# A change to a kernel

A Trainium2 kernel in Tile for eight cores. Each change is traced through the code before it is run; then its result is given, and at the end why.

## The inputs

From the reference program:

~~~python
kernel_name = 'mk_conv_seq_d1_conv_nchw256_4bc06a'
_drawn_inputs = setup_float32
def setup_float32(seed: int = 0):
    np.random.seed(seed)
    _w = jnp.asarray
    def _rec_inputs():
        import jax
        import jax.numpy as jnp
        _gk = jax.random.key(0)
        x = 7.22e-05 + 1 * jax.random.normal(jax.random.fold_in(_gk, 1), (32, 256, 32, 32), jnp.float32)
        return x
    x = _rec_inputs()
    def _L0_conv_setup():
        import jax, jax.numpy as jnp
        import numpy as np
        T_FRAME = 8
        BN_EPS = 1e-05
        def _conv1x1(x_flat, w, b):
            return jnp.einsum('oc,ncp->nop', w, x_flat) + b[None, :, None]
        key = jax.random.key(0)
        ks = jax.random.split(key, 9)
        N, C, H, W = (32, 256, 32, 32)
        scale = 1.0 / np.sqrt(C)
        return {'x': jax.random.normal(ks[0], (N, C, H, W), dtype=jnp.float32), 'w1': jax.random.normal(ks[1], (C, C), dtype=jnp.float32) * scale, 'b1': jax.random.normal(ks[2], (C,), dtype=jnp.float32) * 0.01, 'w2': jax.random.normal(ks[3], (C, C), dtype=jnp.float32) * scale, 'b2': jax.random.normal(ks[4], (C,), dtype=jnp.float32) * 0.01, 'w0': jax.random.normal(ks[5], (C, C), dtype=jnp.float32) * scale, 'b0': jax.random.normal(ks[6], (C,), dtype=jnp.float32) * 0.01, 'gamma': jax.random.normal(ks[7], (C,), dtype=jnp.float32) * 0.1 + 1.0, 'beta': jax.random.normal(ks[8], (C,), dtype=jnp.float32) * 0.01}
    _L0_conv_all = _L0_conv_setup()
    _L0_conv_in = {k: v for k, v in _L0_conv_all.items() if k in ('w1', 'b1', 'w2', 'b2', 'w0', 'b0', 'gamma', 'beta', )}
    del _L0_conv_all
    return {
        "x": x,
        "L0_conv_w1": _L0_conv_in["w1"],
        "L0_conv_b1": _L0_conv_in["b1"],
        "L0_conv_w2": _L0_conv_in["w2"],
        "L0_conv_b2": _L0_conv_in["b2"],
        "L0_conv_w0": _L0_conv_in["w0"],
        "L0_conv_b0": _L0_conv_in["b0"],
        "L0_conv_gamma": _L0_conv_in["gamma"],
        "L0_conv_beta": _L0_conv_in["beta"],
    }
def setup_float32(seed=0):
    import zlib
    import numpy as np
    out = dict(_drawn_inputs(seed))
    spreads = {}
    factors = {'L0_conv_b1': 8.0, 'L0_conv_b2': 8.0, 'L0_conv_b0': 8.0, 'L0_conv_beta': 8.0}
    for name, (base, spread) in spreads.items():
        noise = np.random.default_rng([zlib.crc32(name.encode()), seed]).standard_normal(out[name].shape)
        drawn = base * np.exp(spread * noise) if base else spread * noise
        out[name] = jnp.asarray(drawn.astype(out[name].dtype))
    for name, factor in factors.items():
        out[name] = (out[name] * factor).astype(out[name].dtype)
    return out
def setup_inputs():
    return {k: jnp.asarray(v).astype(jnp.bfloat16) for k, v in setup_float32(0).items()}
~~~

## The kernel

This version passes the check below.

~~~python
import contextlib
from concourse import bass, mybir
from concourse.libnrt import PhysicalAddress, logical_to_physical_core_id
from concourse.kernels.custom_comms.operand import get_peer_info
from concourse.masks import make_identity
BF = mybir.dt.bfloat16
F32 = mybir.dt.float32
F32R = mybir.dt.float32r
ET = mybir.EngineType
ACT = mybir.ActivationFunctionType
ALU = mybir.AluOpType
AX = mybir.AxisListType
P = 128
T = 8
NTOT = 32 * 1024
EPS = 1e-5
GROUP = [list(range(8))]
def input_shard_spec():
    return {"x": (("core_a", "core_b"), None, None, None)}
def route_to_rank0(arm):
    lg0 = arm.logical - arm.logical % 8
    p0 = PhysicalAddress.from_phys(
        logical_to_physical_core_id(lg0, arm.node_id_4, trn_type="TRN2"), node_id=arm.node_id_4)
    return get_peer_info(arm.pa, p0)
def kernel(tc, ins, outs):
    nc = tc.nc
    with contextlib.ExitStack() as es:
        es.enter_context(tc.manual_schedule(engines={ET.PE, ET.Activation, ET.DVE, ET.SP}))
        body(tc, nc, ins, outs, es)
def body(tc, nc, ins, outs, es):
    out = outs[0]
    x = ins["x"]
    xv = x.rearrange("f (c p) y z -> f p c (y z)", p=P)
    keep = es.enter_context(tc.sbuf_pool(name="keep", bufs=1))
    ps = es.enter_context(tc.psum_pool(name="ps", bufs=1))
    pr = tc.sbuf_pool(name="pr", bufs=1, side="right")
    prE = pr.__enter__()
    pss = tc.psum_pool(name="pss", bufs=1, side="right")
    psS = pss.__enter__()
    psx = [tc.psum_pool(name="ps0", bufs=1)]
    psx.append(psx[0].__enter__())
    def S_tile(name):
        return psS.tile([P, 2, 512], F32, name=name, tag="S", bufs=2)
    def S3_tile(name):
        return psx[1].tile([P, 2, 512], F32, name=name, tag="S3", bufs=1)
    def u_tile(name, dt=F32, n=512):
        return ps.tile([P, n], dt, name=name, tag="u", bufs=2)
    turn = [0]
    def c_tile(name, n=512):
        turn[0] += 1
        if (turn[0] - 1) % 4 < 2:
            return u_tile(name, n=n)
        return psx[1].tile([P, n], F32, name=name, tag="x", bufs=2)
    w1 = keep.tile([P, 2, 256], BF, name="w1")
    w2 = keep.tile([P, 2, 256], BF, name="w2")
    nc.sync.dma_start(out=w2[:], in_=ins["L0_conv_w2"].rearrange("(o p) c -> p o c", p=P))
    pid = nc.sync.partition_id()
    h = pid % 2
    w0 = keep.tile([P, 2, 256], BF, name="w0")
    xin = keep.tile([P, 2, T, 1024], BF, name="xin")
    vb = keep.tile([2, P], BF, name="vb")
    vecs = keep.tile([4, P], BF, name="vecs")
    def load_half(f, other, eng, h):
        start = 512 - h * 512 if other else h * 512
        eng.dma_start(out=xin[:, :, f, other * 512:(other + 1) * 512], in_=xv[f][:, :, bass.ds(start, 512)])
    def load_x(f):
        load_half(f, 0, nc.sync, h)
        load_half(f, 1, nc.sync, h)
    def row(nm):
        return ins[nm].rearrange("(o p) -> o p", p=P)
    nc.scalar.dma_start(out=w1[:], in_=ins["L0_conv_w1"].rearrange("(o p) c -> p o c", p=P))
    load_x(0)
    nc.sync.dma_start(out=w0[:], in_=ins["L0_conv_w0"].rearrange("(o p) c -> p o c", p=P))
    nc.scalar.dma_start(out=vb[:], in_=row("L0_conv_b1"))
    nc.gpsimd.dma_start(out=vecs[0:2, :], in_=row("L0_conv_gamma"))
    nc.gpsimd.dma_start(out=vecs[2:4, :], in_=row("L0_conv_beta"))
    w0T = keep.tile([P, 2, 256], BF, name="w0T")
    ident = keep.tile([P, P], BF, name="ident")
    make_identity(nc, ident[:])
    p1 = tc.sbuf_pool(name="p1", bufs=1)
    p1e = p1.__enter__()
    junk = p1e.tile([P, 512], BF, name="junk")
    nc.vector.memset(junk[:], 0.0)
    warm = S3_tile("warm")
    def warm_pe(n):
        for _ in range(n):
            nc.tensor.matmul(warm[:, 0, :], lhsT=junk[:, 0:P], rhs=junk[:], start=True, stop=True)
    warm_pe(5)
    z = keep.tile([P, 2, T, 512], BF, name="z")
    stat = keep.tile([P, 2, 2, T], F32, name="stat")
    nc.gpsimd.memset(stat[:], 0.0)
    pkt = [keep.tile([P, 3, 2], F32, name=f"pkt{hf}") for hf in range(2)]
    nmax = keep.tile([P, 28], F32, name="nmax")
    Lsum = keep.tile([P, 28], F32, name="Lsum")
    Rall = keep.tile([P, 28], F32, name="Rall")
    ones = keep.tile([P, 1], BF, name="ones")
    nc.gpsimd.memset(ones[:], 1.0)
    scr = keep.tile([P, 2], F32, name="scr")
    epst = keep.tile([P, 1], F32, name="epst")
    nc.gpsimd.memset(epst[:], EPS)
    load_x(1)
    load_x(2)
    ha = nc.scalar.partition_id() % 2
    for o in range(2):
        nc.sync.dma_start_transpose(out=w0T[:, :, o * P:(o + 1) * P], in_=w0[:, o, :])
    m_sb = keep.tile([P, 2, 256], BF, name="m_sb")
    r_sb = keep.tile([P, 2], F32, name="r_sb")
    vcol = keep.tile([P, 4], F32, name="vcol")
    b1c = keep.tile([P, 2], BF, name="b1c")
    attn = [(0, 0)] + [(t - 1, t - 2) for t in range(2, T)]
    a_of = [0, 0] + list(range(1, 7))
    qs, ETs, VT = {}, {}, {}
    late = []
    def q_mm1(i, half, kh, bank, t=slice(0, 512)):
        nc.tensor.matmul(bank, lhsT=m_sb[:, kh, half * P:(half + 1) * P], rhs=xin[:, kh, attn[i][0], t],
                         start=kh == 0, stop=kh == 1)
    def q_mm(i, half, bank):
        for kh in range(2):
            q_mm1(i, half, kh, bank)
    def do_q0():
        q_tiles(0)
        ta, tb = slice(0, P), slice(P, 512)
        qa = [u_tile(f"q0a{half}", n=P)[:] for half in range(2)]
        qb = [S3_tile("q0b0")[:, 0, 0:384], S_tile("q0b1")[:, 0, 0:384]]
        q_mm1(0, 0, 0, qa[0], ta)
        q_mm1(0, 0, 0, qb[0], tb)
        q_mm1(0, 1, 0, qa[1], ta)
        q_mm1(0, 0, 1, qa[0], ta)
        q_mm1(0, 1, 1, qa[1], ta)
        q_mm1(0, 1, 0, qb[1], tb)
        q_mm1(0, 0, 1, qb[0], tb)
        q_mm1(0, 1, 1, qb[1], tb)
        for t, q in ((ta, qa), (tb, qb)):
            nc.vector.tensor_scalar(qs[0][:, 0, t], q[0], r_sb[:, 0:1], None, ALU.add)
            nc.scalar.activation(qs[0][:, 1, t], q[1], ACT.Identity, bias=r_sb[:, 1:2])
    def q_tiles(i):
        qs[i] = p1e.tile([P, 2, 512], BF, name=f"q{i}", tag="q", bufs=3)
        ETs[i] = (prE if i else keep).tile([P, 8, 512], BF, name=f"ET{i}")
    def q_half(i, half):
        if half == 0:
            q_tiles(i)
        bank = c_tile(f"qp{i}_{half}")
        q_mm(i, half, bank[:])
        if half:
            nc.scalar.activation(qs[i][:, half, :], bank[:], ACT.Identity, bias=r_sb[:, half:half + 1])
        else:
            nc.vector.tensor_scalar(qs[i][:, half, :], bank[:], r_sb[:, half:half + 1], None, ALU.add)
    def do_q(i, banks, on_act=False):
        q_tiles(i)
        for half in range(2):
            q_mm(i, half, banks[half])
        if on_act:
            nc.scalar.activation(qs[i][:, 0, :], banks[0], ACT.Identity, bias=r_sb[:, 0:1])
        else:
            nc.vector.tensor_scalar(qs[i][:, 0, :], banks[0], r_sb[:, 0:1], None, ALU.add)
        nc.scalar.activation(qs[i][:, 1, :], banks[1], ACT.Identity, bias=r_sb[:, 1:2])
    def flush():
        while late:
            late.pop(0)()
    def do_S(i, tb, tile=S_tile, between=None):
        f2 = attn[i][1]
        sp = tile(f"sp{i}_{tb}")
        k = i * 4 + tb
        for kh in range(2):
            for n in range(2):
                nc.tensor.matmul(sp[:, n, :], lhsT=qs[i][:, kh, tb * P:(tb + 1) * P],
                                 rhs=xin[:, kh, f2, n * 512:(n + 1) * 512], start=kh == 0, stop=kh == 1)
        nc.vector.tensor_reduce(nmax[:, k:k + 1], sp[:], AX.XY, ALU.max, negate=True)
        if between:
            between()
        flush()
        E = prE.tile([P, 1024], BF, name=f"E{i}_{tb}", tag="E", bufs=6)
        nc.scalar.activation(E[:], sp[:].rearrange("p n t -> p (n t)"), ACT.Exp, bias=nmax[:, k:k + 1],
                             accum_out=Lsum[:, k:k + 1])
        def norm():
            nc.vector.reciprocal(Rall[:, k:k + 1], Lsum[:, k:k + 1])
            if k < 26:
                nc.gpsimd.tensor_scalar(E[:], E[:], Rall[:, k:k + 1], 1.0, ALU.mult, ALU.mult)
            else:
                nc.vector.tensor_scalar(E[:], E[:], Rall[:, k:k + 1], None, ALU.mult)
            nc.sync.dma_start_transpose(out=ETs[i][:, :, tb * P:(tb + 1) * P], in_=E[:])
        late.append(norm)
    def V_part(hf, f, kh, bank):
        if kh == 0:
            own = hf == 1 or f == T - 1
            VT[hf, f] = (keep if own else p1e).tile([P, 8, P], BF, name=f"VT{hf}_{f}",
                                                    tag=("VTl" if f == T - 1 else "VT1") if own else "VT0",
                                                    bufs=(1 if f == T - 1 else 3) if own else 7)
        for j in range(4):
            t = slice((kh * 4 + j) * P, (kh * 4 + j + 1) * P)
            for c in range(2):
                nc.tensor.matmul(bank[:, j * P:(j + 1) * P], lhsT=xin[:, c, f, t],
                                 rhs=w0T[:, c, hf * P:(hf + 1) * P], start=c == 0, stop=c == 1)
        def evac(act=kh == 1):
            dst = VT[hf, f][:, kh * 4:(kh + 1) * 4, :].rearrange("p j o -> p (j o)")
            if act:
                nc.scalar.copy(dst, bank)
            else:
                nc.vector.tensor_copy(dst, bank)
        return evac
    zps = {}
    def z_mm(hf, f, bank, js, t=slice(0, 512)):
        for j in js:
            nc.tensor.matmul(bank, lhsT=VT[hf, f][:, j, :], rhs=ETs[a_of[f]][:, j, t], start=j == 0, stop=j == 7)
    def z_stats(hf, f, bank, t=slice(0, 512), sums=None, later=False):
        s = [stat[:, hf, k, f:f + 1] for k in range(2)] if sums is None else sums
        n = t.stop - t.start
        sq = keep.tile([P, n], BF, name=f"sq{hf}_{f}_{n}", tag=f"sq{n}", bufs=1)
        nc.vector.tensor_scalar(z[:, hf, f, t], bank, 1.0, None, ALU.mult, ALU.add, accum_out=s[0])
        def square():
            return nc.scalar.activation(sq[:], bank, ACT.Square, scale=NTOT ** 0.5, accum_out=s[1])
        return square if later else square()
    rows = [slice(0, 384), slice(384, 512)]
    def z_last(hf):
        f = order[hf][-1]
        later = []
        for th in range(2):
            bank = c_tile(f"zl{hf}_{th}", n=rows[th].stop - rows[th].start)[:]
            z_mm(hf, f, bank, range(8), rows[th])
            k = [pkt[hf][:, 1 + th, i:i + 1] for i in range(2)]
            if th == 0:
                later.append(z_stats(hf, f, bank, rows[th], k, True))
                nc.vector.tensor_reduce(pkt[hf][:, 0, 0:1], stat[:, hf, 0], AX.X, ALU.add)
                nc.vector.tensor_reduce(pkt[hf][:, 0, 1:2], stat[:, hf, 1], AX.X, ALU.add)
            else:
                nc.scalar.activation(sqb[:], bank, ACT.Square, scale=NTOT ** 0.5, accum_out=k[1])
                nc.vector.tensor_scalar(z[:, hf, f, rows[th]], bank, 1.0, None, ALU.mult, ALU.add, accum_out=k[0])
        return later[0]()
    sqb = keep.tile([P, P], BF, name="sqb")
    order = [list(range(T)), [2, 3, 4, 5, 6, 7, 0, 1]]
    first = {}
    def prep_first(hf):
        first[hf] = zg, xb = [keep.tile([P, 3, 512], BF, name=f"{n}{hf}", tag=n, bufs=1) for n in ("zg", "xb")]
        f = order[hf][0]
        eng = nc.vector if hf else nc.gpsimd
        eng.tensor_scalar(zg[:], z[:, hf, f:f + 3, :], vcol[:, hf:hf + 1], 1.0, ALU.mult, ALU.mult)
        eng.tensor_scalar(xb[:], xin[:, hf, f:f + 3, 0:512], vcol[:, 2 + hf:3 + hf], 1.0, ALU.add, ALU.mult)
    vp = u_tile("vp", BF, 1024)
    nc.tensor.transpose(vp[:, 0:2], vb[:], ident[0:2, 0:2])
    nc.vector.tensor_copy(b1c[:], vp[:, 0:2])
    mp = [S_tile(f"mp{mh}") for mh in range(2)]
    for mh in range(2):
        for oh in range(2):
            nc.tensor.matmul(mp[mh][:, 0, 0:256], lhsT=w1[:, oh, mh * P:(mh + 1) * P], rhs=w2[:, oh, :],
                             start=oh == 0, stop=oh == 1)
    nc.vector.tensor_scalar(m_sb[:, 0, :], mp[0][:, 0, 0:256], 1.0 / 16, None, ALU.mult)
    nc.scalar.activation(m_sb[:, 1, :], mp[1][:, 0, 0:256], ACT.Identity, scale=1.0 / 16)
    rp = u_tile("rp")
    for mh in range(2):
        for oh in range(2):
            nc.tensor.matmul(rp[:, mh:mh + 1], lhsT=w2[:, oh, mh * P:(mh + 1) * P], rhs=b1c[:, oh:oh + 1],
                             start=oh == 0, stop=oh == 1)
    nc.vector.tensor_scalar(r_sb[:], rp[:, 0:2], 1.0 / 16, None, ALU.mult)
    do_q0()
    def prep_vecs():
        wp = c_tile("wp")[:].bitcast(BF)
        nc.tensor.transpose(wp[:, 0:4], vecs[:], ident[0:4, 0:4])
        nc.scalar.copy(vcol[:], wp[:, 0:4])
    do_S(0, 0, S_tile)
    def q1():
        flush()
        do_q(1, [u_tile("q1a")[:], u_tile("q1b")[:]])
    do_S(0, 1, S_tile, between=q1)
    load_half(3, 0, nc.sync, h)
    do_S(0, 2, S3_tile)
    load_half(3, 1, nc.sync, h)
    do_S(0, 3, S_tile)
    do_q(2, [u_tile("q2a")[:], u_tile("q2b")[:]])
    do_S(1, 0, S_tile)
    do_S(1, 1, S3_tile)
    psx[0].__exit__(None, None, None)
    psx[:] = [tc.psum_pool(name="ps1", bufs=1)]
    psx.append(psx[0].__enter__())
    def V0(f):
        def part(kh):
            bank = c_tile(f"v0_{f}_{kh}")[:]
            V_part(0, f, kh, bank)()
        return [lambda: part(0), lambda: part(1)]
    def q(i):
        return [lambda: q_half(i, 0), lambda: q_half(i, 1)]
    def z0(f):
        def first():
            zps[f] = c_tile(f"z0_{f}")[:]
            z_mm(0, f, zps[f], range(4))
        def second():
            z_mm(0, f, zps[f], range(4, 8))
            z_stats(0, f, zps[f])
        return [first], [second]
    zz = [z0(f) for f in range(T - 1)]
    work = [V0(0), [prep_vecs] + V0(1), zz[0][0], zz[0][1], q(3), zz[1][0], zz[1][1], q(4), V0(2), zz[2][0], zz[2][1],
            q(5), V0(3), zz[3][0], zz[3][1], q(6), V0(4), V0(5)[:1], zz[4][0], V0(5)[1:], zz[4][1], V0(6)[:1]]
    for u in range(6, 28):
        for w in work[u - 6]:
            w()
        do_S(u // 4, u % 4)
        if u % 4 in (2, 3) and u < 20:
            load_half(u // 4 + 3, u % 4 - 2, nc.scalar, ha)
    for w in V0(6)[1:] + V0(7):
        w()
    flush()
    nc.scalar.activation(scr[:, 0:1], ones[:], ACT.Sqrt)
    for f in (5, 6):
        for w in zz[f][0] + zz[f][1]:
            w()
    prep_first(0)
    pss.__exit__(None, None, None)
    psy = es.enter_context(tc.psum_pool(name="psy", bufs=1, side="right"))
    def y_tile(name, n=512):
        return psy.tile([P, n], F32, name=name, tag="y", bufs=4)
    p1.__exit__(None, None, None)
    tail = es.enter_context(tc.sbuf_pool(name="tail", bufs=1))
    recv = [tail.tile([P, 8 - 1, T, 512], BF, name="recv0")]
    gath = [keep.tile([P, 24, 2], F32, name=f"gath{hf}") for hf in range(2)]
    z_last(0)
    def V1(f):
        return [V_part(1, f, kh, y_tile(f"v1_{f}_{kh}")[:]) for kh in range(2)]
    def z1(f):
        bank = c_tile(f"z1_{f}")[:]
        z_mm(1, f, bank, range(8))
        return lambda later=False: z_stats(1, f, bank, later=later)
    sm = [keep.tile([P, 10], F32, name=f"sm{hf}") for hf in range(2)]
    def chain(hf):
        st, nvar, rstd, a, b, mg, nb = sm[hf][:, 0:2], *(sm[hf][:, 2 + i:3 + i] for i in range(6))
        g, be = vcol[:, hf:hf + 1], vcol[:, 2 + hf:3 + hf]
        zg, xb = first[hf]
        zo = [z[:, hf, f, :] for f in order[hf][0:3]]
        nc.vector.tensor_reduce(st, gath[hf][:].rearrange("p r k -> p k r"), AX.X, ALU.add)
        nc.vector.scalar_tensor_tensor(nvar, st[:, 0:1], st[:, 0:1], st[:, 1:2], ALU.mult, ALU.subtract)
        nc.vector.scalar_tensor_tensor(mg, st[:, 0:1], 1.0 / NTOT, g, ALU.mult, ALU.mult)
        nc.vector.tensor_scalar(nvar, nvar, 0.0, None, ALU.min)
        nc.scalar.activation(rstd, nvar, ACT.Sqrt, scale=-1.0 / (NTOT * NTOT), bias=epst[:])
        for k in range(2):
            nc.vector.tensor_scalar(zg[:, k, :], zg[:, k, :], mg, None, ALU.subtract)
        nc.vector.reciprocal(rstd, rstd)
        nc.scalar.activation(zg[:, 1, :], zg[:, 1, :], ACT.Identity, scale=rstd)
        nc.vector.scalar_tensor_tensor(nb, mg, -1.0, rstd, ALU.mult, ALU.mult)
        nc.vector.scalar_tensor_tensor(zo[0], zg[:, 0, :], rstd, xb[:, 0, :], ALU.mult, ALU.add)
        nc.scalar.activation(zg[:, 2, :], zg[:, 2, :], ACT.Identity, bias=nb, scale=rstd)
        nc.vector.tensor_tensor(a, g, rstd, ALU.mult)
        nc.vector.tensor_tensor(zo[1], zg[:, 1, :], xb[:, 1, :], ALU.add)
        nc.vector.tensor_tensor(b, nb, be, ALU.add)
        f = order[hf][3]
        nc.vector.tensor_tensor(zo[2], zg[:, 2, :], xb[:, 2, :], ALU.add)
        nc.vector.tensor_scalar(z[:, hf, f, :], z[:, hf, f, :], a, b, ALU.mult, ALU.add)
        add_x(hf, f)
        return a, b
    def add_x(hf, f):
        nc.vector.tensor_tensor(z[:, hf, f, :], z[:, hf, f, :], xin[:, hf, f, 0:512], ALU.add)
    def scale_z(hf, f, a, b):
        nc.scalar.activation(z[:, hf, f, :], z[:, hf, f, :], ACT.Identity, bias=b, scale=a)
    ov = out.rearrange("(v t) (h p) y x -> v h p t (y x)", v=4, h=2)
    n_sem = 16
    def broadcast(cc, sems, hf):
        inc = cc.remote_dma_broadcast_einops(gath[hf][:].rearrange("p (r a) k -> p r (a k)", a=3),
                                             pkt[hf][:].rearrange("p a k -> p (a k)"), remote_sem=sems[n_sem - 1],
                                             repeat="R p f -> S p R f")
        cc.wait_inc(sems[n_sem - 1], inc, acquire=[gath[hf][:]])
    pairs = [[slice(o[2 * k], o[2 * k] + 2) for k in range(4)] for o in order]
    def halves(p):
        return [slice(p.start, p.start + 1), slice(p.start + 1, p.stop)]
    def stores(cc, sems, hf, hold=None):
        parts = halves(pairs[hf][0]) + pairs[hf][1:]
        for arm in tc.SwitchCoreId([ET.Pool, ET.SP], n=256):
            r = arm.logical % 8
            if r == 0:
                cc.wait_entry_barrier(synchronizes=[])
                def send(dst, src):
                    return nc.sync.dma_start(out=dst, in_=src)
                def store(s, fs, hf=hf):
                    src = recv[hf][:, s - 1, fs] if s else z[:, hf, fs]
                    return send(ov[s // 2, hf][:, fs, (s % 2) * 512:(s % 2) * 512 + 512], src)
                def store2(s, fs):
                    if hf == 0 and fs is parts[-1]:
                        if s == 2:
                            store(2, fs)
                        return
                    if fs.stop - fs.start > 1:
                        store(s, fs)
                        store(s + 1, fs)
                    else:
                        send(ov[s // 2, hf][:, fs.start].rearrange("p (r a) -> p r a", r=2),
                             recv[hf][:, s - 1:s + 1, fs.start])
                own = halves(pairs[hf][0]) + halves(pairs[hf][1])
                if hf:
                    for s in range(3, 8):
                        one = store(s, pairs[0][-1], 0)
                        if s == 3:
                            tc.add_manual_dep(one.ins, hold.ins.name, mybir.DependencyInfo(
                                mybir.DependencyClass.Sync, mybir.DependencyReason.DATA), reason="behind the sums")
                        if s > 5:
                            store(0, own.pop(0))
                for fs in own:
                    store(0, fs)
                for k, fs in enumerate(parts):
                    cc.wait_inc(sems[k], 16 * 3, acquire=[recv[hf][:, 0:3, fs]])
                    store(1, fs)
                    store2(2, fs)
                    for s in (4, 6):
                        cc.wait_inc(sems[s // 2 * 5 - 5 + k], 8 * 2, acquire=[recv[hf][:, s - 1:s + 1, fs]])
                        store2(s, fs)
                    if k == 1:
                        store(0, parts[3])
                        store(0, parts[4])
            else:
                i = route_to_rank0(arm)
                for k, fs in enumerate(parts):
                    cc.remote_dma(recv[hf][:, r - 1, fs], z[:, hf, fs], remote_sem=sems[max(r // 2 - 1, 0) * 5 + k],
                                  pid=i.peer_pid, routing_id=i.peer_routing_id, dma_engine_mask=i.peer_dma_mask)
    o1 = order[1]
    with tc.collective(replica_groups=GROUP, shared_outs=[gath[0][:]] + [recv[0][:]], sems=2 * n_sem) as cc:
        broadcast(cc, cc.sems[n_sem:], 0)
        for ev in V1(o1[0]):
            ev()
        v1, s0, v2 = V1(o1[1]), z1(o1[0]), V1(o1[2])
        v1[0](True)
        a, b = chain(0)
        v1[1](True)
        s1, v3 = z1(o1[1]), V1(o1[3])
        for f in range(4, T):
            scale_z(0, f, a, b)
        v2[0](False)
        add_x(0, 4)
        v2[1](False)
        add_x(0, 5)
        s0 = s0(True)
        add_x(0, 6)
        v3[0](False)
        add_x(0, 7)
        s0()
        v3[1]()
        s1()
        stores(cc, cc.sems[n_sem:], 0)
    for k in range(2, T - 2):
        z1(o1[k])()
        for ev in V1(o1[k + 2]):
            ev()
    prep_first(1)
    pr.__exit__(None, None, None)
    tail1 = es.enter_context(tc.sbuf_pool(name="tail1", bufs=1, side="right"))
    recv.append(tail1.tile([P, 8 - 1, T, 512], BF, name="recv1"))
    with tc.collective(replica_groups=GROUP, shared_outs=[gath[1][:]] + [recv[1][:]], sems=n_sem, stream=1) as cc:
        z1(o1[T - 2])()
        hold = z_last(1)
        broadcast(cc, cc.sems, 1)
        a, b = chain(1)
        for f in o1[4:]:
            scale_z(1, f, a, b)
            add_x(1, f)
        stores(cc, cc.sems, 1, hold)
    psx[0].__exit__(None, None, None)
~~~

## The check

Each version is built for the chip and then run in the instruction-level simulator with its race detector on. The run must end, and the outputs must be finite and agree with the reference within bounds. A version can fail by a data race, a semaphore race, a deadlock, NaN or inf, wrong values, a read of memory that it has not written, or a refusal by the build. The simulator fills memory that was never written with NaN and refuses most reads of bytes that still belong to an earlier tile. Tile gives a tile its slot at its first write; tiles of one tag take their slots in the order in which the code first writes them, while other ready work may be reordered; a deadlock over slots is found when the kernel is built. The race detector takes semaphore waits and drains, with what follows from them, as order. Queue order serves between TensorE's matmuls and transposes, except in the row-tile case below; on another engine it does not order a compute instruction's write after an earlier compute instruction's read, whatever the distance. It also counts as data races, when nothing orders them, two engines on one PSUM bank and 32-partition quadrant, reads included; two matmuls from different row tiles of one tiling mode into one bank and quadrant; and two Pool instructions in which different Q7 cores both read or both write the same 16 partitions, the cores being counted from each operand's start partition. A wait on an engine's compute instruction covers its earlier compute instructions. Most reads of SBUF or PSUM bytes last written under another tensor's name are refused, padding included.

## Change 1, to the kernel above

~~~diff
--- before.py
+++ after.py
@@ -17,11 +17,11 @@
 GROUP = [list(range(8))]
 def input_shard_spec():
     return {"x": (("core_a", "core_b"), None, None, None)}
-def route_to_rank0(arm):
-    lg0 = arm.logical - arm.logical % 8
-    p0 = PhysicalAddress.from_phys(
-        logical_to_physical_core_id(lg0, arm.node_id_4, trn_type="TRN2"), node_id=arm.node_id_4)
-    return get_peer_info(arm.pa, p0)
+def route(arm, r):
+    there = arm.logical - arm.logical % 8 + r
+    p = PhysicalAddress.from_phys(
+        logical_to_physical_core_id(there, arm.node_id_4, trn_type="TRN2"), node_id=arm.node_id_4)
+    return get_peer_info(arm.pa, p)
 def kernel(tc, ins, outs):
     nc = tc.nc
     with contextlib.ExitStack() as es:
@@ -134,7 +134,7 @@
             nc.vector.tensor_scalar(qs[0][:, 0, t], q[0], r_sb[:, 0:1], None, ALU.add)
             nc.scalar.activation(qs[0][:, 1, t], q[1], ACT.Identity, bias=r_sb[:, 1:2])
     def q_tiles(i):
-        qs[i] = p1e.tile([P, 2, 512], BF, name=f"q{i}", tag="q", bufs=3)
+        qs[i] = p1e.tile([P, 2, 512], BF, name=f"q{i}", tag="q", bufs=5)
         ETs[i] = (prE if i else keep).tile([P, 8, 512], BF, name=f"ET{i}")
     def q_half(i, half):
         if half == 0:
@@ -169,7 +169,7 @@
         if between:
             between()
         flush()
-        E = prE.tile([P, 1024], BF, name=f"E{i}_{tb}", tag="E", bufs=6)
+        E = prE.tile([P, 1024], BF, name=f"E{i}_{tb}", tag="E", bufs=12)
         nc.scalar.activation(E[:], sp[:].rearrange("p n t -> p (n t)"), ACT.Exp, bias=nmax[:, k:k + 1],
                              accum_out=Lsum[:, k:k + 1])
         def norm():
@@ -180,12 +180,12 @@
                 nc.vector.tensor_scalar(E[:], E[:], Rall[:, k:k + 1], None, ALU.mult)
             nc.sync.dma_start_transpose(out=ETs[i][:, :, tb * P:(tb + 1) * P], in_=E[:])
         late.append(norm)
+    for f in range(T):
+        VT[0, f] = (p1e if f < T - 1 else keep).tile([P, 8, P], BF, name=f"VT0_{f}", tag=f"VT0_{f}" if f < T - 1 else "VTl")
     def V_part(hf, f, kh, bank):
-        if kh == 0:
-            own = hf == 1 or f == T - 1
-            VT[hf, f] = (keep if own else p1e).tile([P, 8, P], BF, name=f"VT{hf}_{f}",
-                                                    tag=("VTl" if f == T - 1 else "VT1") if own else "VT0",
-                                                    bufs=(1 if f == T - 1 else 3) if own else 7)
+        if kh == 0 and hf:
+            VT[1, f] = keep.tile([P, 8, P], BF, name=f"VT1_{f}", tag="VTl" if f == T - 1 else "VT1",
+                                 bufs=1 if f == T - 1 else 3)
         for j in range(4):
             t = slice((kh * 4 + j) * P, (kh * 4 + j + 1) * P)
             for c in range(2):
@@ -256,6 +256,15 @@
         wp = c_tile("wp")[:].bitcast(BF)
         nc.tensor.transpose(wp[:, 0:4], vecs[:], ident[0:4, 0:4])
         nc.scalar.copy(vcol[:], wp[:, 0:4])
+    def exchange():
+        with tc.collective(replica_groups=GROUP, shared_outs=[VT[0, f][:, 4:8, :] for f in range(T)], sems=1, stream=2) as cc:
+            for arm in tc.SwitchCoreId([ET.Pool], n=256):
+                i = route(arm, arm.logical % 8 ^ 1)
+                for f in range(T):
+                    cc.remote_dma(VT[0, f][:, 4:8, :], VT[0, f][:, 0:4, :], remote_sem=cc.sems[0], pid=i.peer_pid,
+                                  routing_id=i.peer_routing_id, dma_engine_mask=i.peer_dma_mask)
+                cc.wait_inc(cc.sems[0], bin(i.peer_dma_mask).count("1") * T,
+                            acquire=[VT[0, f][:, 4:8, :] for f in range(T)])
     do_S(0, 0, S_tile)
     def q1():
         flush()
@@ -272,36 +281,37 @@
     psx[:] = [tc.psum_pool(name="ps1", bufs=1)]
     psx.append(psx[0].__enter__())
     def V0(f):
-        def part(kh):
-            bank = c_tile(f"v0_{f}_{kh}")[:]
-            V_part(0, f, kh, bank)()
-        return [lambda: part(0), lambda: part(1)]
+        V_part(0, f, 0, c_tile(f"v0_{f}")[:])(f % 2 == 1)
     def q(i):
         return [lambda: q_half(i, 0), lambda: q_half(i, 1)]
     def z0(f):
-        def first():
-            zps[f] = c_tile(f"z0_{f}")[:]
-            z_mm(0, f, zps[f], range(4))
-        def second():
-            z_mm(0, f, zps[f], range(4, 8))
-            z_stats(0, f, zps[f])
-        return [first], [second]
-    zz = [z0(f) for f in range(T - 1)]
-    work = [V0(0), [prep_vecs] + V0(1), zz[0][0], zz[0][1], q(3), zz[1][0], zz[1][1], q(4), V0(2), zz[2][0], zz[2][1],
-            q(5), V0(3), zz[3][0], zz[3][1], q(6), V0(4), V0(5)[:1], zz[4][0], V0(5)[1:], zz[4][1], V0(6)[:1]]
+        def part(k):
+            if k == 0:
+                zps[f] = c_tile(f"z0_{f}")[:]
+            z_mm(0, f, zps[f], range(2 * k, 2 * k + 2))
+            if k == 3:
+                z_stats(0, f, zps[f])
+        return [lambda k=k: part(k) for k in range(4)]
+    work = {6: [lambda: V0(0), lambda: V0(1)], 7: [prep_vecs, lambda: V0(2), lambda: V0(3)],
+            8: [lambda: V0(4), lambda: V0(5)], 9: [lambda: V0(6), lambda: V0(7)], 10: q(3), 11: q(4), 12: q(5), 13: q(6)}
+    zq = [w for f in range(T - 1) for w in z0(f)]
+    for u in range(14, 28):
+        work[u] = [zq.pop(0) for _ in range(2 if u % 2 == 0 else 1)]
+    loads = {6: [(4, 0), (5, 0)], 7: [(6, 0), (7, 0)], 8: [(4, 1)], 10: [(5, 1)], 14: [(6, 1)], 16: [(7, 1)]}
     for u in range(6, 28):
-        for w in work[u - 6]:
+        for w in work[u]:
             w()
         do_S(u // 4, u % 4)
-        if u % 4 in (2, 3) and u < 20:
-            load_half(u // 4 + 3, u % 4 - 2, nc.scalar, ha)
-    for w in V0(6)[1:] + V0(7):
-        w()
+        for f, o in loads.get(u, ()):
+            load_half(f, o, nc.scalar, ha)
+        if u == 10:
+            exchange()
+    while len(zq) > 8:
+        zq.pop(0)()
     flush()
     nc.scalar.activation(scr[:, 0:1], ones[:], ACT.Sqrt)
-    for f in (5, 6):
-        for w in zz[f][0] + zz[f][1]:
-            w()
+    while zq:
+        zq.pop(0)()
     prep_first(0)
     pss.__exit__(None, None, None)
     psy = es.enter_context(tc.psum_pool(name="psy", bufs=1, side="right"))
@@ -311,9 +321,11 @@
     tail = es.enter_context(tc.sbuf_pool(name="tail", bufs=1))
     recv = [tail.tile([P, 8 - 1, T, 512], BF, name="recv0")]
     gath = [keep.tile([P, 24, 2], F32, name=f"gath{hf}") for hf in range(2)]
-    z_last(0)
     def V1(f):
         return [V_part(1, f, kh, y_tile(f"v1_{f}_{kh}")[:]) for kh in range(2)]
+    for ev in V1(order[1][0]):
+        ev()
+    z_last(0)
     def z1(f):
         bank = c_tile(f"z1_{f}")[:]
         z_mm(1, f, bank, range(8))
@@ -402,15 +414,13 @@
                         store(0, parts[3])
                         store(0, parts[4])
             else:
-                i = route_to_rank0(arm)
+                i = route(arm, 0)
                 for k, fs in enumerate(parts):
                     cc.remote_dma(recv[hf][:, r - 1, fs], z[:, hf, fs], remote_sem=sems[max(r // 2 - 1, 0) * 5 + k],
                                   pid=i.peer_pid, routing_id=i.peer_routing_id, dma_engine_mask=i.peer_dma_mask)
     o1 = order[1]
     with tc.collective(replica_groups=GROUP, shared_outs=[gath[0][:]] + [recv[0][:]], sems=2 * n_sem) as cc:
         broadcast(cc, cc.sems[n_sem:], 0)
-        for ev in V1(o1[0]):
-            ev()
         v1, s0, v2 = V1(o1[1]), z1(o1[0]), V1(o1[2])
         v1[0](True)
         a, b = chain(0)
~~~

### Trace

1. Hunks in order.
- `route_to_rank0` becomes `route(arm, r)`: the destination rank is now a parameter.
- Tag "q" goes from 3 to 5 slots, in p1.
- Tag "E" goes from 6 to 12 slots, in pr.
- The eight `VT[0, f]` tiles are created up front: seven tags `VT0_f` in p1, and "VTl" in keep. `V_part` creates only the hf=1 tiles.
- `exchange()` is new: one semaphore, stream 2, remote copies of j=0..3 into the peer's j=4..7.
- `V0(f)` computes only kh=0. `z0` is cut into four parts. The work and load tables are new.
- `V1(order[1][0])` moves ahead of `z_last(0)` and of the collective.
- The senders use `route(arm, 0)`.

2. Route. For logical 13 and r=0, `there` = 13 - 5 + 0 = 8, as before. In the exchange, `arm.logical % 8 ^ 1` binds as (13 % 8) ^ 1 = 4, so `there` = 12, the pair partner. The stores send rank s to `ov[s // 2, hf]` with columns `(s % 2) * 512`, so ranks 2k and 2k+1 hold the same eight frames.

3. Does the received half have the right token order? A core with h=0 holds tokens 0:512 in columns 0:512 and 512:1024 in the rest. With h=1 the start is 512 for its own half and 0 for the other. The partner's j=0..3 are therefore exactly this core's tokens for j=4..7. The ET blocks follow the same xin column order, so the sums match.

4. Space, in bytes per partition with rounding to 32. Keep:
- w1, w2, w0: 3072; xin: 32768; vb and vecs: 512; w0T: 1024; ident: 256; z: 16384. Running sum 54016.
- stat 128, two pkt 64, nmax/Lsum/Rall 384, ones/scr/epst 96, m_sb 1024, r_sb/vcol/b1c 96. Sum 55808.
- ET0 8192, VTl 2048, VT1 6144, sq512 1024, sq384 768, sqb 256. Sum 74240.
- zg and xb 6144, gath 384, sm 128. Sum 80896.

p1 is 1024 + 5*2048 + 7*2048 = 25600. pr is 6*8192 + 12*2048 = 73728. The first phase needs 180224. After p1 closes, recv0 takes 7*8*512*2 = 57344, which gives 80896 + 73728 + 57344 = 211968. The Trainium skill's SBUF page gives 224 KiB active less 16 KiB of descriptor scratch, about 208 KiB = 212992. So about 850 bytes remain. Once pr closes, 80896 + 2*57344 = 195584 fits easily. Any hidden builder allocation above that would break the middle phase; none is printed.

5. Are the loads early enough? `V0(4)` and `V0(5)` run at u=8; their own halves are issued after u=6. `V0(6)` and `V0(7)` run at u=9; theirs are issued after u=7. Scores at u=20 read frame 4 entirely; its second half is issued at u=8. Scores at u=24 read frame 5, second half issued at u=10. The second halves of 6 and 7, issued at 14 and 16, serve only the hf=1 values. Frame 3 is loaded before u=4. All eight frames have both writes before their readers.

6. Slots. q0..q4 fill five slots. q5, written at u=12, takes q0's slot, whose last read is `do_S(0, 3)`. q6 at u=13 takes q1's, last read at u=7. E number 12 takes E number 0's slot, freed by its transpose; the norm for tile 0 was flushed at u=1. There is no cycle. In PSUM, c_tile goes round two "u" and two "x" banks. V and q banks are evacuated at once, and from u=14 only one z bank is open at a time, each with four parts run in order.

7. The z schedule. From u=14 to 27 it takes seven pairs and seven singles, 21 of 28 parts. The rest is 7, so `while len(zq) > 8` runs no trips and the last loop does them all. Frame 4, parts 16 to 19, falls at u=24..26 and needs ET3, complete after u=15 plus its flush. Frame 5's first part at u=27 needs ET4, complete after u=19. Frame 6 ends after the flush. `start=j == 0` and `stop=j == 7` keep their places across the parts.

8. Are j=4..7 read before they are written? The local `V_part` no longer writes them. The writer is the peer's `remote_dma`, and `cc.wait_inc(..., acquire=[VT[0, f][:, 4:8, :] ...])` names all eight slices. `exchange()` stands after u=10, and the first reader of j=4 is part 2 of frame 0 at u=14. The tile and the name are the same, so the acquire makes the PE read follow the wait.

9. Semaphore value. Each copy adds one per engine in its mask. The later waits show 16*3 for ranks 1 to 3 and 8*2 for two ranks of 4 to 7, so the mask count is the increment. Eight copies give T times the count, 128 for sixteen engines. The wait uses this core's mask towards the partner, whereas the increments come from the partner's mask. For two cores of one pair these should agree; the definition of `get_peer_info` is not printed. Only the full total is waited for, and only the partner posts on this semaphore, so no partial value is trusted.

10. Can the two cores wait on each other? Both arms issue all eight sends before waiting, and the sends read only local V0 values from u=6..9. Pool's stall delays the norms, but the peer's sends need no norm behind that stall. E's twelve slots absorb the delay. No cycle appears.

11. Transposes. SP transposes run throughout, and the Trainium skill's page on hangs describes a DMA hang on trn2 when transposes are in flight together with remote writes both ways between cores. That is this pattern on silicon. Tile orders transposes against local remote sends; an arriving write is not visibly held off. The described check looks for races, values and stalls in a simulator, so this is a hardware concern not shown to be modelled there.

12. Reuse of the source. VT0 bytes in p1 become recv0, and VTl becomes `VT[1, 7]`. The send reads j=0..3, and its accesses are tracked on those tiles, so release depends on that reader. The next collective also has recv0 in `shared_outs`, so remote writers wait for its readiness. How a local send's completion is tracked is not printed.

13. V1 moved. Frame 2 of xin is loaded, w0T is set, psy is open, and `z1(o1[0])` still comes later. "VT1" has three slots for frames 2, 3 and 4 as before.

14. Weighing. No certain fault was found. The riskiest new access is PE's read of `VT[0, f][:, 4:8]`, closed by the acquire in `wait_inc`. The remaining risks are the margin of about 850 bytes and the collective amid transposes. The forecast is that it should pass.

Verdict before the run: it passes the check (chance of passing: 69 in 100).

### Result

The version passed the check.

## Why change 1 passed

A near version deadlocked:

~~~text
concourse.bass_interp.DeadlockException: Deadlock detected!
Tile q6_2806 (needed by I-2811, InstTensorScalarPtr from kernel.py::147) is waiting for a slot of tag 'q' of pool 'p1' (bufs=3); all of that tag's slots are held by q3_434, q4_2764, q5_2785.
Tile sp3_3_2846 (needed by I-2847, InstMatmult from kernel.py::166) is waiting for a slot of tag 'S' of pool 'pss' (bufs=2); all of that tag's slots are held by sp3_1_2816, sp3_2_2832.
If the tiles on a line above must be live at the same time, raise bufs= for their tag or give some of them another tag.
[cut]
~~~

From that version to this one:

~~~diff
--- before.py
+++ after.py
@@ -135,5 +135,5 @@
             nc.scalar.activation(qs[0][:, 1, t], q[1], ACT.Identity, bias=r_sb[:, 1:2])
     def q_tiles(i):
-        qs[i] = p1e.tile([P, 2, 512], BF, name=f"q{i}", tag="q", bufs=3)
+        qs[i] = p1e.tile([P, 2, 512], BF, name=f"q{i}", tag="q", bufs=5)
         ETs[i] = (prE if i else keep).tile([P, 8, 512], BF, name=f"ET{i}")
     def q_half(i, half):
@@ -258,5 +258,5 @@
         nc.scalar.copy(vcol[:], wp[:, 0:4])
     def exchange():
-        with tc.collective(replica_groups=GROUP, shared_outs=[VT[0, f][:, 4:8, :] for f in range(T)], sems=1) as cc:
+        with tc.collective(replica_groups=GROUP, shared_outs=[VT[0, f][:, 4:8, :] for f in range(T)], sems=1, stream=2) as cc:
             for arm in tc.SwitchCoreId([ET.Pool], n=256):
                 i = route(arm, arm.logical % 8 ^ 1)
~~~

The easiest place to break was tag "q". The change moves the query projections together: `10: q(3), 11: q(4), 12: q(5), 13: q(6)`. q3 is still read by `do_S(3, 3)` at u=15, so at u=13 q3, q4, q5 and q6 are all live.

With `bufs=3`, q6 needs q3's slot. The message says so: I-2811, a DVE `tensor_scalar` evacuation, waits while q3, q4 and q5 hold all the slots. q3 is freed only after sp3_3's matmuls. Those wait for a slot of tag 'S', held by sp3_1 and sp3_2. Their `tensor_reduce` comes after I-2811 in the code, and `manual_schedule` lists DVE, so that link is likely queue order behind I-2811. This closes the cycle.

With `bufs=5`, q6 takes q1's slot, last read at u=7, and nothing waits on a later instruction. By count four slots would also serve, with q6 on q2's slot, last read at u=11 (not run).

The older passing kernel also had three slots, but there `q(6)` ran at u=21, after q3's last read at u=15.

The rule, first write takes the slot and the build finds the cycle, comes from the check's text and the message. The near version's missing `stream=2` is not named by the printed part of the message.

The trace in hindsight. Step 6 decided it: "q6 at u=13 takes q1's, last read at u=7" is right.

Step 8 is false where it puts "part 2 of frame 0 at u=14". u=14 pops parts 0 and 1; part 2, the first reader of j=4, runs at u=15. The acquire still covers it.

Step 10's "before waiting" and "Pool's stall" treat `wait_inc` as holding Pool. By default it executes nothing; accesses to the acquired buffers wait.

Step 4's sums recount to 211968 of about 208 KiB, and the build accepted them. Steps 9 and 12 rested partly on unprinted lines: the mask's definition and send tracking; the run raised no objection to either. Step 11's "That is this pattern on silicon" goes too far. As that step says next, Tile keeps transposes apart from this core's own remote sends, while the cycle of cores on the page it cites needs a transpose in flight with both the arriving write and the one sent. A transpose beside an arriving write is not visibly excluded in the passing version, and the check does not settle it for the chip.

To carry over. When projections are moved closer together in a manually ordered kernel, count how many tiles of their tag are live at the last one's first write. Check that the slot it takes was last read by code that precedes it.
